# Two-layer macaron transformer with routed experts, token-statistics attention and rotary attention

A Trainium2 kernel in Tile, and a series of changes to it. Each change is traced through the code, then its result is given.

The kernel keeps 16 batches of 512 tokens in SBUF as `x` and runs routed GELU experts, a token-statistics attention and the experts again, then gated ReLU experts, rotary attention and the ReLU experts again. Tokens are sorted by expert with indirect DMAs into `rows_in`, processed in blocks of 256 rows, and gathered from `rows_out` with an accumulating DMA. Generators such as `stats` and `gates` are stepped in turn by `abreast`, so their code interleaves. Buffers come from tagged rings: `mi` has two PSUM banks in the first phase, and `lane_ring` names the slots of up to six lanes. The scheduler derives the semaphores from the accesses to each tile, and a slot is reused only after its last reader.

## The inputs

The reference program's inputs, by name, type and shape:

~~~text
L0_attn_x: float32 [16, 512, 128]
L0_attn_qkv_w: float32 [128, 128]
L0_attn_temp: float32 [16, 1]
L0_attn_out_w: float32 [128, 128]
L0_attn_out_b: float32 [128]
L0_ffn_W1: float32 [4, 128, 512]
L0_ffn_b1: float32 [4, 512]
L0_ffn_W2: float32 [4, 512, 128]
L0_ffn_b2: float32 [4, 128]
L0_ffn_Wg: float32 [128, 4]
L0_ffn_bg: float32 [4]
L1_attn_w_qkv: float32 [128, 384]
L1_attn_w_proj: float32 [128, 128]
L1_attn_b_proj: float32 [128]
L1_ffn_expert_sel: float32 [32, 128]
L1_ffn_keys: float32 [32, 128, 64]
L1_ffn_values: float32 [32, 64, 128]
~~~

## The kernel

This version passes the check below.

~~~python
from contextlib import ExitStack
import concourse.bass as bass
import concourse.tile as tile
from concourse import mybir
from concourse._compat import with_exitstack
from concourse.masks import make_identity
F32 = mybir.dt.float32
F32R = mybir.dt.float32r
BF16 = mybir.dt.bfloat16
I32 = mybir.dt.int32
AF = mybir.ActivationFunctionType
ALU = mybir.AluOpType
AX = mybir.AxisListType
PSUM = bass.MemoryType.PSUM
DRAM = bass.MemoryType.DRAM
P = 128
NB = 16
T = 4
N = T * P
H = 16
HD = 8
E0, NC0 = 4, 4
E1, NC1 = 32, 16
UE = P // E1
TOPK = 4
LN_EPS = 1e-5
SCALE = HD**-0.5
HR = 3 * HD
KS = 4 * HR
KM = KS + 8
NKZ = 4
VS = 16
BLK = 256
BT = BLK // P
GROUPS = (((0, 4), (4, 10), (10, 16)), ((0, 4), (4, 10), (10, 16)))
XG = 9
GM = max(b - a for k in GROUPS for a, b in k)
MAXBLK = GM * N // BLK + E0 - 1
RING = 5
AHEAD = 2
CLEAR = 3
PAIR = 1
GATES = 4
STATS = 6
FILL = 1
LEAD_IN = 11
LEAD = 24
BANKS_GELU = {"p1": 3, "p2": 2, "acc": 1, "mi": 2}
BANKS = {"p1": 3, "p2": 3, "acc": 1, "mi": 1}
SHARED = {"pr0": "hs", "pr1": "hh", "onl": "rb", "stage": "hh", "rope": "hl"}
@with_exitstack
def macaron(ctx: ExitStack, tc: tile.TileContext, a: dict, out: bass.AP):
    nc = tc.nc
    vec, act, gps, sync = nc.vector, nc.scalar, nc.gpsimd, nc.sync
    const = ctx.enter_context(tc.tile_pool(name="const", bufs=1))
    work = ctx.enter_context(tc.tile_pool(name="work", bufs=1))
    dram = ctx.enter_context(tc.tile_pool(name="dram", bufs=1, space=DRAM))
    pools = {"work": work, "const": const}
    banks = {}
    def share_psum(**bufs):
        if banks:
            pools["psum_stack"].close()
        stack = pools["psum_stack"] = ctx.enter_context(ExitStack())
        pools["ps"] = stack.enter_context(tc.tile_pool(name="ps", bufs=1, space=PSUM, reuse_waits="tile"))
        banks.update(bufs)
    share_psum(**BANKS_GELU)
    def psum(tag, shape=(P, N), dtype=F32):
        return pools["ps"].tile(list(shape), dtype, tag=tag, name=tag, bufs=banks[tag])
    def sb(tag, shape=(P, N), dtype=F32, bufs=1, pool="work"):
        return pools[pool].tile(list(shape), dtype, tag=SHARED.get(tag, tag), name=tag, bufs=bufs)
    def bc(ap, shape):
        return ap.to_broadcast(list(shape))
    def mm(out_, lhsT, rhs, start, stop):
        nc.tensor.matmul(out_, lhsT=lhsT, rhs=rhs, start=start, stop=stop)
    def mm3(out_, w, xs, start=True, stop=True):
        mm(out_, w[1], xs[0], start, False)
        mm(out_, w[0], xs[1], False, False)
        mm(out_, w[0], xs[0], False, stop)
    x = []
    def load_x(b):
        xb = const.tile([P, T, P], F32, tag=f"x{b}", name=f"x{b}")
        sync.dma_start(out=xb, in_=a["x"][b].rearrange("(p t) d -> p t d", t=T))
        x.append(xb)
    def held(name, shape, src, dtype=F32, pool="const"):
        t = sb(name, shape, dtype, pool=pool)
        sync.dma_start(out=t, in_=src)
        return t
    def split(name, cols, src, pool="const"):
        parts = [sb(name + p, (P, cols), F32R, pool=pool) for p in "hl"]
        for c in range(0, cols, N):
            w = min(N, cols - c)
            st = sb("stage", bufs=RING)[:, :w]
            sync.dma_start(out=st, in_=src[:, c : c + w])
            hi, lo = (p[:, c : c + w] for p in parts)
            act.copy(hi, st)
            vec.tensor_tensor(lo, st, hi, ALU.subtract)
        return parts
    def swap_pool(old, new, side):
        if old:
            stacks[old].close()
        stacks[new] = ctx.enter_context(ExitStack())
        pools[new] = stacks[new].enter_context(
            tc.tile_pool(name=new, bufs=1, side=side, reuse_waits="tile")
        )
    stacks = {}
    swap_pool(None, "lanes", "left")
    swap_pool(None, "early", "right")
    for b in range(*GROUPS[0][0]):
        load_x(b)
    ident = const.tile([P, P], F32, tag="ident", name="ident")
    make_identity(nc, ident)
    identb = const.tile([P, P], BF16, tag="identb", name="identb")
    vec.tensor_copy(identb, ident)
    identr = const.tile([P, P], F32R, tag="identr", name="identr")
    vec.tensor_copy(identr, ident)
    mhalf = const.tile([P, T], F32, tag="mhalf", name="mhalf")
    gps.memset(mhalf, -0.5)
    wg = held("wg", (P, E0), a["wg"])
    bg = held("bg", (P, E0), a["bg"])
    rank = held("rank", (P, E0), a["rank"])
    below = held("below", (P, P), a["below"], BF16)
    ones = held("ones", (P, P), a["ones"], BF16)
    onesf = held("onesf", (P, T * NB), a["onesf"])
    starts = held("starts", (P, MAXBLK), a["starts"])
    b1 = held("b1", (P, NC0, E0), a["b1"])
    b2 = held("b2", (P, E0), a["b2"])
    b2h = const.tile([P, E0], F32, tag="b2h", name="b2h")
    vec.tensor_scalar(b2h, b2, 0.5, None, ALU.mult)
    zero = sb("yrow", (P, BLK), bufs=2, pool="early")
    vec.memset(zero, 0.0)
    nblk = lambda k, g: (GROUPS[k][g][1] - GROUPS[k][g][0]) * N // BLK + E0 - 1
    rows_in, rows_out = [], []
    for g in range(max(len(k) for k in GROUPS)):
        n = max(nblk(k, g) for k in range(2) if g < len(GROUPS[k]))
        rows_in.append(dram.tile([n * BLK, P], F32, tag=f"rin{g}", name=f"rin{g}"))
        rows_out.append(dram.tile([n * BLK, P], F32, tag=f"rout{g}", name=f"rout{g}"))
    def clear(g, lo, hi):
        sync.dma_start(
            out=rows_in[g][lo * BLK : hi * BLK, :].rearrange("(p r) d -> p r d", p=P),
            in_=bc(zero.rearrange("p (r d) -> p r d", d=P)[:, :1, :], (P, (hi - lo) * BLK // P, P)),
        )
    w1s = sb("w1s", (P, E0, 2, NC0 * P), F32R, pool="early")
    def stash(e):
        st = sb("stage", bufs=RING)
        sync.dma_start(out=st, in_=a["w1"][e])
        act.copy(w1s[:, e, 0, :], st)
        vec.tensor_tensor(w1s[:, e, 1, :], st, w1s[:, e, 0, :], ALU.subtract)
    def normed(bs, who, where, eng=None):
        most, *small = {"s": (PAIR, F32, 4, "lanes"), "g": (GATES, F32, 3, "early")}.get(who, (1, F32, 2))
        n = len(bs)
        st = sb(who + "st", (P, most, T, 6), F32, 1, *small[2:])
        mv = sb(who + "mv", (P, most, T, 2), *small)
        for i, b in enumerate(bs):
            for t in range(T):
                vec.bn_stats(st[:, i, t, :], x[b][:, t, :])
                vec.bn_aggr(mv[:, i, t, :], st[:, i, t, :])
        rs = sb(who + "rs", (P, most, T), *small)
        vec.tensor_scalar(rs[:, :n, :], mv[:, :n, :, 1], LN_EPS, None, ALU.add)
        gps.tensor_tensor(rs[:, :n, :], rs[:, :n, :], bc(mhalf[:, None, :], (P, n, T)), ALU.pow)
        yield
        xns = []
        for i, b in enumerate(bs):
            tag, bufs, pool = where(i)
            xn = sb(tag, (P, T, P), bufs=bufs, pool=pool)
            for t in range(T):
                (eng or vec).tensor_scalar(
                    xn[:, t, :], x[b][:, t, :], mv[:, i, t, 0:1], rs[:, i, t : t + 1], ALU.subtract, ALU.mult
                )
            xns.append(xn)
        return xns
    def turned(xn, ring="mi"):
        tp = psum(ring, xn.shape)
        for t in range(xn.shape[1]):
            nc.tensor.transpose(tp[:, t, :], xn[:, t, :], ident)
        return tp.rearrange("p t d -> p (t d)")
    def halves(tp, tags, bufs=1, pool="work"):
        xh = sb(tags[0], tp.shape, F32R, bufs, pool)
        act.copy(xh, tp)
        xl = sb(tags[1], tp.shape, F32R, bufs, pool)
        vec.tensor_tensor(xl, tp, xh, ALU.subtract)
        return xh, xl
    def add_back(b, yt, ring="mi"):
        tp = psum(ring, (P, T, P))
        for t in range(T):
            nc.tensor.transpose(tp[:, t, :], yt[:, t * P : (t + 1) * P], ident)
        vec.tensor_tensor(x[b], tp, x[b], ALU.add)
    def abreast(gens):
        gens = list(gens)
        while gens:
            gens = [g for g in gens if next(g, StopIteration) is not StopIteration]
            yield
    def staggered(gens):
        gens, live = list(gens), []
        while gens or live:
            live += gens[:1]
            del gens[:1]
            live = [g for g in live if next(g, StopIteration) is not StopIteration]
            yield
    groups = {}
    rows = {}
    def gates(k, g, bs, ring=lambda i: ("xf", GATES, "early")):
        lo, hi = GROUPS[k][g]
        if bs[0] == lo:
            groups[k, g] = {"oh": sb("oh", (P, T * GM, E0), BF16, bufs=4, pool="early")}
        oh = groups[k, g]["oh"]
        xns = yield from normed(bs, "g", lambda i: ("xg", XG, "early"))
        yield
        yield from abreast(
            gate(k, g, b, xns[i], oh[:, (b - lo) * T : (b - lo + 1) * T, :], ring(i)) for i, b in enumerate(bs)
        )
    def gate(k, g, b, xn, oh, ring):
        rows[k, b] = xn
        xf = sb(ring[0], bufs=ring[1], pool=ring[2])
        act.copy(xf, turned(xn))
        yield
        lp = psum("mi", (P, T, E0))
        for t in range(T):
            mm(lp[:, t, :], xf[:, t * P : (t + 1) * P], wg, True, True)
        lg = sb("lg0", (P, T, E0), bufs=STATS, pool="early")
        vec.tensor_tensor(lg, lp, bc(bg[:, None, :], (P, T, E0)), ALU.add)
        yield
        mx = sb("mx0", (P, T), bufs=STATS, pool="early")
        vec.tensor_reduce(mx, lg, AX.X, ALU.max)
        eq = sb("eq0", (P, T, E0), bufs=STATS, pool="early")
        vec.tensor_tensor(eq, lg, bc(mx[:, :, None], (P, T, E0)), ALU.is_equal)
        rk = sb("rk0", (P, T, E0), bufs=STATS, pool="early")
        vec.tensor_tensor(rk, eq, bc(rank[:, None, :], (P, T, E0)), ALU.mult)
        mr = sb("mr0", (P, T), bufs=STATS, pool="early")
        vec.tensor_reduce(mr, rk, AX.X, ALU.max)
        ins = vec.tensor_tensor(oh, rk, bc(mr[:, :, None], (P, T, E0)), ALU.is_equal)
        groups[k, g].setdefault("chosen", []).append(ins)
    def place(k, g):
        lo, hi = GROUPS[k][g]
        n = (hi - lo) * T
        nb = nblk(k, g)
        oh = groups[k, g]["oh"][:, :n, :]
        flat = oh.rearrange("p n e -> p (n e)")
        cp = psum("mi", (P, 2, n, E0))
        mm(cp[:, 0, :, :].rearrange("p n e -> p (n e)"), ones, flat, True, True)
        mm(cp[:, 1, :, :].rearrange("p n e -> p (n e)"), below, flat, True, True)
        cnt = sb("cnt", (P, T * GM, E0), pool="early")[:, :n, :]
        vec.tensor_copy(cnt, cp[:, 0, :, :])
        off = sb("off", (P, T * GM, E0), pool="early")[:, :n, :]
        vec.tensor_tensor(off, cp[:, 1, :, :], cnt, ALU.subtract)
        cum = sb("cum", (P, E0, T * GM), pool="early")[:, :, :n]
        for e in range(E0):
            vec.tensor_tensor_scan(cum[:, e, :], onesf[:, :n], cnt[:, :, e], 0.0, ALU.mult, ALU.add)
        vec.tensor_tensor(off, off, cum.rearrange("p e n -> p n e"), ALU.add)
        al = sb("al", (P, E0), I32, pool="early")
        vec.tensor_scalar(al, cum[:, :, n - 1], float(BLK - 1), None, ALU.add)
        sh = BLK.bit_length() - 1
        vec.tensor_scalar(al, al, sh, sh, ALU.logical_shift_right, ALU.logical_shift_left)
        alf = sb("alf", (P, E0), pool="early")
        vec.tensor_copy(alf, al)
        st = sb("st", (P, E0), pool="early")
        vec.tensor_tensor_scan(st, onesf[:, :E0], alf, 0.0, ALU.mult, ALU.add)
        vec.tensor_tensor(st, st, alf, ALU.subtract)
        vec.tensor_tensor(off, off, bc(st[:, None, :], (P, n, E0)), ALU.add)
        vec.tensor_tensor(off, off, oh, ALU.mult)
        posf = sb("posf", (P, T * GM), pool="early")[:, :n]
        vec.tensor_reduce(posf, off, AX.X, ALU.add)
        pos = sb("pos", (P, T * GM), I32, bufs=4, pool="early")
        groups[k, g]["placed"] = vec.tensor_copy(pos[:, :n], posf)
        groups[k, g]["pos"] = pos
        ge = sb("ge", (P, MAXBLK, E0), pool="early")[:, :nb, :]
        vec.tensor_tensor(
            ge, bc(starts[:, :nb, None], (P, nb, E0)), bc(st[:, None, :], (P, nb, E0)), ALU.is_ge
        )
        ids = sb("ids", (P, MAXBLK), bufs=2, pool="early")
        vec.tensor_reduce(ids[:, :nb], ge, AX.X, ALU.add)
        idi = sb("idi", (P, MAXBLK), I32, bufs=4, pool="early")
        vec.tensor_scalar(idi[:, :nb], ids[:, :nb], -1.0, None, ALU.add)
        groups[k, g]["ids"] = idi
        vec.tensor_tensor(ge[:, :, : E0 - 1], ge[:, :, : E0 - 1], ge[:, :, 1:], ALU.subtract)
        bp = sb("bp", (P, MAXBLK, NC0 + 1, E0), pool="early")[:, :nb, :, :]
        for c in range(NC0):
            vec.tensor_tensor(bp[:, :, c, :], ge, bc(b1[:, None, c, :], (P, nb, E0)), ALU.mult)
        vec.tensor_tensor(bp[:, :, NC0, :], ge, bc(b2h[:, None, :], (P, nb, E0)), ALU.mult)
        bias = sb("bias", (P, MAXBLK, NC0 + 1), bufs=4, pool="early")
        vec.tensor_reduce(bias[:, :nb, :], bp, AX.X, ALU.add)
        groups[k, g]["bias"] = bias
    def scatter(k, g):
        lo, hi = GROUPS[k][g]
        pos = groups[k, g]["pos"]
        key = f"scatter{k}{g}"
        for b in range(lo, hi):
            for t in range(T):
                i = (b - lo) * T + t
                ins = gps.indirect_dma_start(
                    out=rows_in[g][:, :],
                    out_offset=bass.IndirectOffsetOnAxis(ap=pos[:, i : i + 1], axis=0),
                    in_=rows[k, b][:, t, :],
                    in_offset=None,
                ).ins
                if i:
                    tc.declare_no_dep(ins, group=key, reason="no two tokens have the same position")
                tc.add_to_no_dep_group(key, ins)
                groups[k, g]["sent"] = ins
                yield
    def load_block(k, g, j):
        e = nc.values_load(
            groups[k, g]["ids"][0:1, j : j + 1],
            engines=[mybir.EngineType.SP],
            min_val=0,
            max_val=E0 - 1,
            skip_runtime_bounds_check_because="it counts which of the E0 experts start by then, less one",
        )
        xb = sb("xb", (P, BT, P), bufs=AHEAD + 1, pool="early")
        groups[k, g]["load"] = sync.dma_start(
            out=xb, in_=rows_in[g][j * BLK : (j + 1) * BLK, :].rearrange("(p t) d -> p t d", t=BT)
        )
        w1 = sb("bw1", (P, 2, NC0 * P), F32R, bufs=AHEAD + 1, pool="early")
        sync.dma_start(
            out=w1.bitcast(F32), in_=w1s.bitcast(F32)[:, bass.ds(e, 1), :, :].rearrange("p o k n -> p (o k) n")
        )
        w2 = sb("bw2", (P, NC0 * P), bufs=AHEAD + 1, pool="early")
        sync.dma_start(out=w2, in_=a["w2"][bass.ds(e, 1)].rearrange("o p n -> p (o n)"))
        return halves(turned(xb, "p2"), ("bxh", "bxl"), AHEAD + 1, "early"), (w1[:, 0, :], w1[:, 1, :]), w2
    def block(k, g, j, xs, w1, w2):
        bias = groups[k, g]["bias"]
        acc = psum("acc", (P, BLK))
        for c in range(NC0):
            hp = psum("p1", (P, BLK))
            mm3(hp, [m[:, c * P : (c + 1) * P] for m in w1], xs)
            hs = sb("hs", (P, BLK), bufs=RING)
            act.activation(hs, hp, AF.Gelu, bias=bias[:, j, c : c + 1])
            mm(acc, w2[:, c * P : (c + 1) * P], hs, c == 0, c == NC0 - 1)
        yt = sb("ysT", (P, BT, P), bufs=2, pool="early")
        act.activation(
            yt.rearrange("p t d -> p (t d)"), acc, AF.Identity, bias=bias[:, j, NC0 : NC0 + 1], scale=0.5
        )
        yr = sb("yrow", (P, BT, P), bufs=2, pool="early")
        vec.tensor_copy(yr, turned(yt, "p2").rearrange("p (t d) -> p t d", t=BT))
        sync.dma_start(out=rows_out[g][j * BLK : (j + 1) * BLK, :].rearrange("(p t) d -> p t d", t=BT), in_=yr)
    def blocks(k, g, beside=()):
        n = nblk(k, g)
        due = []
        beside = iter(beside)
        for j in range(n + AHEAD):
            if j < n:
                due.append(load_block(k, g, j))
                with tc.issue_after(groups[k, g]["load"].ins):
                    next(beside, None)
            if j >= AHEAD:
                block(k, g, j - AHEAD, *due.pop(0))
        run(beside)
    def gather(k, g, b):
        pos = groups[k, g]["pos"]
        for t in range(T):
            i = (b - GROUPS[k][g][0]) * T + t
            gps.indirect_dma_start(
                out=x[b][:, t, :],
                out_offset=None,
                in_=rows_out[g][: nblk(k, g) * BLK, :],
                in_offset=bass.IndirectOffsetOnAxis(ap=pos[:, i : i + 1], axis=0),
                compute_op=ALU.add,
            )
    def stats(g, bs, first):
        xns = yield from normed(bs, "s", lambda i: lane_ring(first + i, 0))
        yield
        yield from abreast(stat(*c) for c in zip(bs, xns, range(first, STATS)))
        yield from gates(1, g, bs, lambda i: lane_ring(first + i, 2))
    def lane_ring(lane, i):
        if lane < 2:
            return f"s{i}", 2, "work"
        if lane < 4:
            return ("hh", "hl")[lane - 2], RING, "work"
        return f"f{lane}{i}", 1, "lanes"
    def stat(b, xn, lane):
        def buf(tag, shape=(P, N), dtype=F32):
            if tag in ("s0", "s1", "s2", "s3", "s4"):
                ring, bufs, pool = lane_ring(lane, int(tag[1]))
                return sb(ring, shape, dtype, bufs, pool)
            return sb(tag, shape, dtype, STATS, "lanes")
        tp = turned(xn)
        xh = buf("s1", dtype=F32R)
        act.copy(xh, tp)
        xl = buf("s2", dtype=F32R)
        vec.tensor_tensor(xl, tp, xh, ALU.subtract)
        xs = (xh, xl)
        yield
        wp = psum("mi")
        mm3(wp, wtok, xs)
        wsq = buf("s4")
        ss = buf("ss", (P, 1))
        act.activation(wsq, wp, AF.Square, accum_out=ss)
        w = buf("s3")
        act.copy(w, wp)
        yield
        rn = buf("rn", (P, 1))
        vec.tensor_scalar(rn, ss, 1e-24, None, ALU.max)
        vec.reciprocal(rn, rn)
        hn = buf("hn", (P, H))
        vec.tensor_scalar(hn, headt, rn, None, ALU.mult)
        yield
        sp = psum("mi", (P, T, H))
        for t in range(T):
            mm(sp[:, t, :], wsq[:, t * P : (t + 1) * P], hn, True, True)
        mx = buf("mxs", (P, T))
        vec.tensor_reduce(mx, sp, AX.X, ALU.max)
        ex = buf("exs", (P, T, H))
        vec.tensor_tensor(ex, sp, bc(mx[:, :, None], (P, T, H)), ALU.subtract)
        act.activation(ex, ex, AF.Exp)
        yield
        den = buf("dens", (P, T))
        vec.tensor_reduce(den, ex, AX.X, ALU.add)
        rden = buf("rdens", (P, T))
        vec.reciprocal(rden, den)
        pi = buf("pi", (P, T, H))
        vec.tensor_tensor(pi, ex, bc(rden[:, :, None], (P, T, H)), ALU.mult)
        pix = buf("s0", (P, T * H, HD))
        vec.tensor_copy(pix, bc(pi.rearrange("p t h -> p (t h)")[:, :, None], (P, T * H, HD)))
        yield
        tp = turned(pix.rearrange("p (t h) d -> p t (h d)", t=T))
        pit = buf("s2")
        spi = buf("spi", (P, 1))
        act.activation(pit, tp, AF.Copy, accum_out=spi)
        prod = buf("s1")
        dr = buf("dr", (P, 1))
        vec.scalar_tensor_tensor(prod, pit, 1.0, wsq, ALU.mult, ALU.mult, accum_out=dr)
        rp = buf("rp", (P, 1))
        vec.tensor_scalar(rp, spi, 1e-8, None, ALU.add)
        vec.reciprocal(rp, rp)
        at = buf("at", (P, 1))
        vec.tensor_scalar(at, dr, rp, 1.0, ALU.mult, ALU.add)
        vec.reciprocal(at, at)
        ot = buf("s4")
        vec.scalar_tensor_tensor(ot, w, at, pit, ALU.mult, ALU.mult)
        yield
        yp = psum("mi")
        mm(yp, wout, ot, True, True)
        yt = buf("s1")
        act.activation(yt, yp, AF.Identity, bias=bout, scale=-1.0)
        yield
        add_back(b, yt)
    relu_in = {}
    def relu_prep(b):
        (xn,) = yield from normed((b,), "r", lambda i: ("s0", 2, "work"))
        yield
        tp = turned(xn)
        xs = halves(tp, ("s1", "s2"), 2)
        xf = sb("s4", bufs=2)
        act.copy(xf, tp)
        yield
        lp = psum("mi", (P, T, E1))
        for t in range(T):
            mm(lp[:, t, :], xf[:, t * P : (t + 1) * P], wsel, True, True)
        g = sb("g", (P, T, E1 + TOPK))
        vec.memset(g[:, :, E1:], -1.0)
        act.activation(g[:, :, :E1], lp, AF.Sigmoid)
        yield
        top = sb("top", (P, T, 8))
        rest = sb("rest", (P, T, E1 + TOPK))
        for t in range(T):
            vec.max(top[:, t, :], g[:, t, :E1])
        vec.memset(top[:, :, TOPK:], -1.0)
        yield
        for t in range(T):
            vec.match_replace(rest[:, t, :], top[:, t, :], g[:, t, :], 0.0)
        yield
        gf = sb("gf", (P, T, E1))
        vec.tensor_tensor(gf, g[:, :, :E1], rest[:, :, :E1], ALU.subtract)
        gs = sb("gs", (P, T, 3, E1), BF16)
        vec.tensor_copy(gs[:, :, 0, :], gf)
        vec.tensor_tensor(gf, gf, gs[:, :, 0, :], ALU.subtract)
        vec.tensor_copy(gs[:, :, 1, :], gf)
        vec.tensor_tensor(gs[:, :, 2, :], gf, gs[:, :, 1, :], ALU.subtract)
        yield
        tp = psum("mi", (3 * E1, N), BF16)
        for t in range(T):
            nc.tensor.transpose(tp[:, t * P : (t + 1) * P], gs[:, t, :, :].rearrange("p k e -> p (k e)"), identb)
        gt = sb("gt", (3 * E1, N), BF16)
        act.copy(gt, tp)
        yield
        gp = psum("mi")
        mm(gp, sel1, gt, True, True)
        gate_ = sb("s3", bufs=2)
        act.copy(gate_, gp)
        relu_in[b] = (xs, gate_)
    def relu(b, hurried):
        xs, gate_ = relu_in.pop(b)
        acc = psum("acc")
        for c in range(NC1):
            hp = psum("p1")
            mm3(hp, [w[:, c * P : (c + 1) * P] for w in keys], xs)
            hg = sb("hs", bufs=RING)
            vec.scalar_tensor_tensor(hg, hp, 0.0, gate_, ALU.max, ALU.mult)
            hh = sb("hh", dtype=F32R, bufs=RING)
            act.copy(hh, hg)
            hl = sb("hl", dtype=F32R, bufs=RING)
            (vec if hurried or c % 4 == 3 else gps).tensor_tensor(hl, hg, hh, ALU.subtract)
            mm3(acc, [w[:, c * P : (c + 1) * P] for w in vals], (hh, hl), c == 0, c == NC1 - 1)
            yield
        yt = sb("yt", bufs=2)
        act.activation(yt, acc, AF.Copy, scale=0.5)
        add_back(b, yt, "p2")
    def store(b):
        sync.dma_start(out=out[b].rearrange("(p t) d -> p t d", t=T), in_=x[b])
    pads = {}
    def make_pads():
        swap_pool("early", "late", "right")
        late = pools["late"]
        pat = late.tile([P, 4], F32, tag="pat", name="pat")
        sync.dma_start(out=pat, in_=a["pat"])
        for i in range(2):
            t = late.tile([P, T, H + 1, VS], F32, tag=f"v{i}", name=f"v{i}")
            gps.memset(t, 0.0)
            gps.memset(t[:, :, :, HD : HD + 1], 1.0)
            pads[f"v{i}"] = t
            yield
        for i in range(NKZ):
            for j in range(4):
                t = late.tile([KM, N], F32R, tag=f"kz{i}{j}", name=f"kz{i}{j}")
                gps.memset(t[:KS, :].bitcast(F32), 0.0)
                vec.tensor_copy(t[KS:KM, :], bc(pat[KS:KM, j : j + 1], (KM - KS, N)))
                pads[f"kz{i}{j}"] = t
                yield
    ready = {}
    def attn_prep(b):
        (xn,) = yield from normed((b,), "a", lambda i: ("s0", 2, "work"), eng=gps)
        yield
        xs = halves(turned(xn), ("s4", "s0"), 2)
        yield
        d = ready[b] = {}
        for n in ("q", "k"):
            t12 = []
            for part, tab in ((n, wts["cos"]), (n + "s", wts["sin"])):
                pp = psum("mi")
                mm3(pp, wts[part], xs)
                t = sb("rope", bufs=RING)
                vec.tensor_tensor(t, pp, tab, ALU.mult)
                t12.append(t)
                yield
            f = t12[0]
            gps.tensor_tensor(f, f, t12[1], ALU.add)
            h = sb("qkh", dtype=F32R, bufs=2, pool="late")
            act.copy(h, f)
            lo = sb("qkl", dtype=F32R, pool="late")
            gps.tensor_tensor(lo, f, h, ALU.subtract)
            dt = dram.tile([H, HR, N], F32, tag=f"{n}d", name=f"{n}d", bufs=2)
            for i, s in enumerate((h, h, lo) if n == "q" else (h, lo, h)):
                gps.dma_start(out=dt[:, i * HD : (i + 1) * HD, :], in_=s.bitcast(F32))
            d[n] = dt
            yield
        vp = pads[f"v{b % 2}"]
        wv = wts["v"]
        vps = psum("mi", (P, T, P))
        for t in range(T):
            tok = slice(t * P, (t + 1) * P)
            mm(vps[:, t, :], xs[1][:, tok], wv[0], True, False)
            mm(vps[:, t, :], xs[0][:, tok], wv[1], False, False)
            mm(vps[:, t, :], xs[0][:, tok], wv[0], False, True)
        for t in range(T):
            act.copy(vp[:, t, :H, :HD], vps[:, t, :].rearrange("p (h d) -> p h d", d=HD))
    units = {}
    def load_unit(u):
        b, g = divmod(u, 4)
        d = ready[b]
        qt = sb("qt", (KM, N), F32R, bufs=NKZ, pool="late")
        sync.dma_start(out=qt[:KS, :].bitcast(F32), in_=d["q"][4 * g : 4 * g + 4].rearrange("h r n -> (h r) n"))
        kz = []
        for j in range(4):
            t = pads[f"kz{u % NKZ}{j}"]
            sync.dma_start(out=t[HR * j : HR * (j + 1), :].bitcast(F32), in_=d["k"][4 * g + j])
            kz.append(t)
        units[u] = qt, kz
    def maxima(u):
        qt, kz = units[u]
        mneg = sb("mneg", (P, T, 4), bufs=3, pool="late")
        for t in range(T):
            for j in range(4):
                sp = psum("p1")
                mm(sp, qt[:KS, t * P : (t + 1) * P], kz[j][:KS, :], True, True)
                vec.tensor_reduce(mneg[:, t, j : j + 1], sp, AX.X, ALU.max, negate=True)
                if t < T - 1 or j < 3:
                    yield
        mh = sb("mh", (P, T, 4, 2), F32R, bufs=3, pool="late")
        vec.tensor_copy(mh[:, :, :, 0], mneg)
        vec.tensor_tensor(mh[:, :, :, 1], mneg, mh[:, :, :, 0], ALU.subtract)
        tp = psum("mi", (8, N), F32R)
        for t in range(T):
            nc.tensor.transpose(tp[:, t * P : (t + 1) * P], mh[:, t, :, :].rearrange("p j k -> p (j k)"), identr)
        act.copy(qt[KS:KM, :], tp)
        yield
    behind = []
    accs = {}
    def score(u, kt, j):
        qt, kz = units[u]
        sp = psum("p2")
        mm(sp, kz[j][:KM, kt * P : (kt + 1) * P], qt[:KM, :], True, True)
        pr = sb(f"pr{kt % 2}", bufs=RING)
        act.activation(pr, sp, AF.Exp, scale=SCALE)
        behind.append((u, kt, j, pr))
    def products(od):
        four = behind[:4]
        del behind[:4]
        u, kt = four[0][:2]
        b, g = divmod(u, 4)
        if kt == 0:
            accs[u] = psum("acc")
        acc = accs[u]
        with tc.manual_schedule(engines={mybir.EngineType.PE}):
            for *_, j, pr in reversed(four):
                vh = pads[f"v{b % 2}"][:, kt, 4 * g + j : 4 * g + j + 2, :].rearrange("p h d -> p (h d)")
                mm(acc[32 * j : 32 * j + 32, :], vh, pr, kt == 0, kt == T - 1)
        if kt == T - 1:
            os = sb("os", bufs=2, pool="late")
            act.copy(os, accs.pop(u))
            act.dma_start(out=od[b][g], in_=os)
    def attn_end(b, od):
        rows_ = od.rearrange("g (j r) n -> (g j) r n", r=32)
        ov = sb("ov", pool="late")
        gps.dma_start(out=ov, in_=rows_[:, :HD, :])
        den = sb("den", (P, N // HD), pool="late")
        gps.dma_start(out=den, in_=rows_[:, HD, :].rearrange("h (c w) -> h c w", c=HD))
        vec.reciprocal(den, den)
        rd = dram.tile([H, N], F32, tag="rd", name="rd", bufs=2)
        gps.dma_start(out=rd.rearrange("h (c w) -> h c w", c=HD), in_=den)
        rb = sb("rb", pool="late")
        gps.dma_start(out=rb, in_=bc(rd[:, None, :], (H, HD, N)))
        gps.tensor_tensor(ov, ov, rb, ALU.mult)
        oh = sb("onh", dtype=F32R, pool="late")
        act.copy(oh, ov)
        ol = sb("onl", dtype=F32R, pool="late")
        gps.tensor_tensor(ol, ov, oh, ALU.subtract)
        yield
        yp = psum("mi")
        mm3(yp, wts["proj"], (oh, ol))
        yt = sb("yt", bufs=2)
        act.activation(yt, yp, AF.Identity, bias=wts["bproj"])
        yield
        add_back(b, yt)
    def run(gen):
        for _ in gen:
            pass
    def abreast_of(group, most):
        lo, hi = group
        n = -(-(hi - lo) // most)
        cuts = [lo + (hi - lo) * i // n for i in range(n + 1)]
        return [range(p, q) for p, q in zip(cuts, cuts[1:])]
    def relus(hurried=0, after=None, beside=(), from_=0):
        beside = iter(beside)
        run(relu_prep(0))
        yield
        for b in range(NB):
            prep = relu_prep(b + 1) if b + 1 < NB else iter(())
            for _ in relu(b, b < hurried):
                next(prep, None)
                if b >= from_:
                    next(beside, None)
            run(prep)
            if after:
                after(b)
            yield
        run(beside)
    nk = [len(k) for k in GROUPS]
    run(abreast(gates(0, 0, (b,)) for b in range(*GROUPS[0][0])))
    place(0, 0)
    for b in range(GROUPS[0][0][1], NB):
        load_x(b)
    clear(0, 0, rows_in[0].shape[0] // BLK)
    ahead = [gates(0, 1, bs) for bs in abreast_of(GROUPS[0][1], GATES)]
    for i, gen in enumerate(ahead):
        with tc.issue_after(groups[0, 0]["chosen"][1].ins if i == 0 else groups[0, 0]["placed"].ins):
            next(gen)
    run(scatter(0, 0))
    with tc.issue_after(groups[0, 0]["placed"].ins):
        for e in range(E0):
            stash(e)
        for gen in ahead:
            run(gen)
    place(0, 1)
    wtok = split("wtok", P, a["wtok"])
    temp = held("temp", (P, H), a["temp"])
    heads = held("heads", (P, H), a["heads"])
    headt = const.tile([P, H], F32, tag="headt", name="headt")
    vec.tensor_tensor(headt, heads, temp, ALU.mult)
    wout = held("wout", (P, P), a["wout"])
    bout = held("bout", (P, 1), a["bout"])
    wsel = held("wsel", (P, E1), a["wsel"])
    sel1 = held("sel1", (3 * E1, P), a["sel1"], BF16)
    blocks(0, 0, beside=(clear(g, j, min(j + CLEAR, n)) for g in (1, 2) for n in (rows_in[g].shape[0] // BLK,) for j in range(0, n, CLEAR)))
    run(scatter(0, 1))
    for bs in abreast_of(GROUPS[0][2], GATES):
        run(gates(0, 2, bs))
    place(0, 2)
    carry = [scatter(0, 2)]
    for g in range(nk[0]):
        if g == nk[0] - 1:
            run(abreast(carry))
            carry = []
        if g:
            blocks(0, g)
        for bs in abreast_of(GROUPS[0][g], STATS):
            for b in bs:
                gather(0, g, b)
            run(abreast(carry))
            carry = []
            run(abreast(stats(g, bs[i : i + PAIR], i) for i in range(0, len(bs), PAIR)))
        place(1, g)
        carry = [scatter(1, g)]
    run(abreast(carry))
    swap_pool("lanes", "weights", "left")
    keys = split("keys", NC1 * P, a["keys"], pool="weights")
    vals = split("vals", NC1 * P, a["vals"], pool="weights")
    nu, ns = 4 * NB, 64 * NB
    agenda = {}
    wts = {}
    ods = {}
    maxs = (s for u in range(nu) for s in maxima(u))
    taken = 0
    loaded = 0
    def spread(gen, steps):
        for s in steps:
            agenda.setdefault(s, []).append(gen)
    def load_to(n):
        nonlocal loaded
        while loaded < min(n, nu):
            load_unit(loaded)
            loaded += 1
    def take(n):
        nonlocal taken
        while taken < min(n, ns):
            next(maxs, None)
            taken += 1
    def lead_in():
        yield from make_pads()
        for n in ("q", "qs", "k", "ks", "v", "proj"):
            wts[n] = split("w" + n, P, a["w" + n], pool="late")
            yield
        for n, shape in (("bproj", (P, 1)), ("cos", (P, N)), ("sin", (P, N))):
            wts[n] = held(n, shape, a[n], pool="late")
        for b in range(1, NB):
            spread(attn_prep(b), [64 * b - 100 + 4 * i for i in range(9)] + [64 * b - 48])
        for _ in attn_prep(0):
            yield
            yield
        for s in sorted(k for k in agenda if k < 0):
            for gen in agenda[s]:
                next(gen, None)
            yield
        load_to(NKZ - 1)
        yield
        for n in range(0, LEAD, 2):
            take(n + 2)
            yield
    first = relus(FILL, beside=lead_in(), from_=LEAD_IN)
    for g in range(nk[1]):
        if g == nk[1] - 1:
            next(first)
        blocks(1, g)
        if g == nk[1] - 1:
            share_psum(**BANKS)
            for _ in range(FILL):
                next(first)
        with tc.issue_after(groups[1, min(g + 1, nk[1] - 1)]["sent"]):
            for b in range(*GROUPS[1][g]):
                gather(1, g, b)
    run(first)
    for s in range(ns):
        u, n = divmod(s, 16)
        if s % 64 == 0:
            ods[s // 64] = dram.tile([4, P, N], F32, tag="od", name="od", bufs=2)
        score(u, *divmod(n, 4))
        for gen in agenda.get(s, ()):
            next(gen, None)
        if n == 2:
            load_to(u + NKZ)
        take(s + 1 + LEAD)
        if len(behind) > 7:
            products(ods)
            if (s - 7) % 64 == 60:
                spread(attn_end((s - 7) // 64, ods[(s - 7) // 64]), (s + 1, s + 25, s + 28))
        if s == ns - 48:
            second = relus(after=store)
            next(second)
    while behind:
        products(ods)
    end = attn_end(NB - 1, ods[NB - 1])
    next(end)
    for s in sorted(k for k in agenda if k >= ns):
        for gen in agenda[s]:
            next(gen, None)
    next(second)
    run(end)
    run(second)
def _constants():
    import ml_dtypes
    import numpy as np
    f = np.float32
    inv = f(1.0) / f(10000.0) ** (np.arange(0, HD, 2, dtype=f) / f(HD)) * f(3.0)
    ang = np.arange(N, dtype=f)[:, None] * inv[None, :]
    tabs = []
    for v, sign in ((np.cos(ang), 1.0), (np.sin(ang), -1.0)):
        v = v.astype(f).reshape(P, T, HD // 2, 1) * np.array([sign, 1.0], f)
        v = v.reshape(P, T, HD).transpose(2, 1, 0).reshape(HD, N)
        tabs.append(np.tile(v, (H, 1)))
    sel1 = np.zeros((3, E1, P), f)
    for e in range(E1):
        sel1[:, e, e * UE : (e + 1) * UE] = 1.0
    heads = np.zeros((P, H), f)
    heads[np.arange(P), np.arange(P) // HD] = 1.0
    pat = np.zeros((P, 4), f)
    for j in range(4):
        pat[KS + 2 * j : KS + 2 * j + 2, j] = 1.0
    return {
        "cos": tabs[0],
        "sin": tabs[1],
        "below": np.triu(np.ones((P, P), f), 1).astype(ml_dtypes.bfloat16),
        "ones": np.ones((P, P), ml_dtypes.bfloat16),
        "onesf": np.ones((P, T * NB), f),
        "starts": np.tile(np.arange(MAXBLK, dtype=f) * BLK, (P, 1)),
        "sel1": sel1.reshape(3 * E1, P).astype(ml_dtypes.bfloat16),
        "heads": heads,
        "pat": pat,
        "rank": np.tile(np.arange(E0, 0, -1, dtype=f), (P, 1)),
    }
def kernel(**inputs):
    import numpy as np
    import concourse.bacc as bacc
    from concourse.bass_utils import run_bass_kernel_spmd
    v = {k: np.asarray(t) for k, t in inputs.items()}
    wqkv = v["L1_attn_w_qkv"].reshape(P, 3, P)
    swapped = wqkv.reshape(P, 3, P // 2, 2)[:, :, :, ::-1].reshape(P, 3, P)
    laid = {
        "x": v["L0_attn_x"],
        "wtok": v["L0_attn_qkv_w"].T,
        "temp": np.broadcast_to(v["L0_attn_temp"].reshape(1, H), (P, H)),
        "wout": v["L0_attn_out_w"].T,
        "bout": v["L0_attn_out_b"].reshape(P, 1),
        "w1": v["L0_ffn_W1"],
        "b1": v["L0_ffn_b1"].reshape(E0, NC0, P).transpose(2, 1, 0),
        "w2": v["L0_ffn_W2"].reshape(E0, NC0, P, P).transpose(0, 2, 1, 3).reshape(E0, P, NC0 * P),
        "b2": v["L0_ffn_b2"].T,
        "wg": v["L0_ffn_Wg"],
        "bg": np.broadcast_to(v["L0_ffn_bg"].reshape(1, E0), (P, E0)),
        "wq": wqkv[:, 0],
        "wqs": swapped[:, 0],
        "wk": wqkv[:, 1],
        "wks": swapped[:, 1],
        "wv": wqkv[:, 2],
        "wproj": v["L1_attn_w_proj"],
        "bproj": v["L1_attn_b_proj"].reshape(P, 1),
        "wsel": v["L1_ffn_expert_sel"].T,
        "keys": v["L1_ffn_keys"].reshape(E1, P, NC1, UE).transpose(1, 2, 0, 3).reshape(P, NC1 * P),
        "vals": v["L1_ffn_values"].reshape(E1, NC1, UE, P).transpose(0, 2, 1, 3).reshape(P, NC1 * P),
        **_constants(),
    }
    nc = bacc.Bacc("TRN2", target_bir_lowering=False, num_devices=1)
    arrays, aps = {}, {}
    for name, t in laid.items():
        t = np.ascontiguousarray(t)
        arrays[f"in_{name}"] = t
        aps[name] = nc.dram_tensor(f"in_{name}", t.shape, mybir.dt.from_np(t.dtype), kind="ExternalInput").ap()
    out = nc.dram_tensor("out", (NB, N, P), F32, kind="ExternalOutput").ap()
    with tile.TileContext(nc, schedule_with_timeline_sim=True) as tc:
        macaron(tc, aps, out)
    r = run_bass_kernel_spmd(nc, [arrays], core_ids=[0])
    return r.results[0]["out"]
~~~

## The check

Each version is built for the chip and then run in the instruction-level simulator with its race detector on. The run must end, and the outputs must be finite and agree with the reference within bounds. A version can fail by a data race (a PSUM bank conflict among them), a semaphore race, a deadlock, NaN or inf, wrong values, a read of memory that it has not written, or a refusal by the build. The simulator fills memory that was never written with NaN and refuses most reads of bytes that still belong to an earlier tile. Tile gives a tile its slot at its first write; tiles of one tag take their slots in the order in which the code first writes them, while other ready work may be reordered; a deadlock over slots is found when the kernel is built.

## Change 1, to the kernel above

~~~diff
--- before.py
+++ after.py
@@ -216,16 +216,16 @@
         lp = psum("mi", (P, T, E0))
         for t in range(T):
             mm(lp[:, t, :], xf[:, t * P : (t + 1) * P], wg, True, True)
-        lg = sb("lg0", (P, T, E0), bufs=STATS, pool="early")
+        lg = sb("lg0", (P, T, E0), bufs=GATES, pool="early")
         vec.tensor_tensor(lg, lp, bc(bg[:, None, :], (P, T, E0)), ALU.add)
         yield
-        mx = sb("mx0", (P, T), bufs=STATS, pool="early")
+        mx = sb("mx0", (P, T), bufs=GATES, pool="early")
         vec.tensor_reduce(mx, lg, AX.X, ALU.max)
-        eq = sb("eq0", (P, T, E0), bufs=STATS, pool="early")
+        eq = sb("eq0", (P, T, E0), bufs=GATES, pool="early")
         vec.tensor_tensor(eq, lg, bc(mx[:, :, None], (P, T, E0)), ALU.is_equal)
-        rk = sb("rk0", (P, T, E0), bufs=STATS, pool="early")
+        rk = sb("rk0", (P, T, E0), bufs=GATES, pool="early")
         vec.tensor_tensor(rk, eq, bc(rank[:, None, :], (P, T, E0)), ALU.mult)
-        mr = sb("mr0", (P, T), bufs=STATS, pool="early")
+        mr = sb("mr0", (P, T), bufs=GATES, pool="early")
         vec.tensor_reduce(mr, rk, AX.X, ALU.max)
         ins = vec.tensor_tensor(oh, rk, bc(mr[:, :, None], (P, T, E0)), ALU.is_equal)
         groups[k, g].setdefault("chosen", []).append(ins)
@@ -295,7 +295,6 @@
                 if i:
                     tc.declare_no_dep(ins, group=key, reason="no two tokens have the same position")
                 tc.add_to_no_dep_group(key, ins)
-                groups[k, g]["sent"] = ins
                 yield
     def load_block(k, g, j):
         e = nc.values_load(
@@ -385,7 +384,7 @@
         ss = buf("ss", (P, 1))
         act.activation(wsq, wp, AF.Square, accum_out=ss)
         w = buf("s3")
-        act.copy(w, wp)
+        vec.tensor_copy(w, wp)
         yield
         rn = buf("rn", (P, 1))
         vec.tensor_scalar(rn, ss, 1e-24, None, ALU.max)
@@ -679,6 +678,9 @@
     bout = held("bout", (P, 1), a["bout"])
     wsel = held("wsel", (P, E1), a["wsel"])
     sel1 = held("sel1", (3 * E1, P), a["sel1"], BF16)
+    def gathered(k, g):
+        for b in range(*GROUPS[k][g]):
+            gather(k, g, b)
     blocks(0, 0, beside=(clear(g, j, min(j + CLEAR, n)) for g in (1, 2) for n in (rows_in[g].shape[0] // BLK,) for j in range(0, n, CLEAR)))
     run(scatter(0, 1))
     for bs in abreast_of(GROUPS[0][2], GATES):
@@ -753,9 +755,7 @@
             share_psum(**BANKS)
             for _ in range(FILL):
                 next(first)
-        with tc.issue_after(groups[1, min(g + 1, nk[1] - 1)]["sent"]):
-            for b in range(*GROUPS[1][g]):
-                gather(1, g, b)
+        gathered(1, g)
     run(first)
     for s in range(ns):
         u, n = divmod(s, 16)
~~~

The change cuts the rings `lg0`, `mx0`, `eq0`, `rk0` and `mr0` from six buffers to four, moves the copy of `wp` into `w` to the vector engine, and drops the `issue_after` on `sent` around the last gathers. Two things are to be checked: whether six gates abreast can always get slots in the shortened rings, and whether each `gather` still follows the writes of `rows_out` it reads.

Group 1 holds six batches and `PAIR` is 1, so six `gate` generators step together. Their `xf` tiles come from `lane_ring(first + i, 2)`: two slots of `s2`, one each in `hh` and `hl`, then `f42` and `f52`. No `xf` waits for another gate, so all six transposes leave the two `mi` banks and the `lp` tiles follow. Four `lg` tiles fill `lg0`, and `lp` five and six hold both banks until `lg` one and two are released. Their readers, the `mx` reduce and the `eq` compare, need no PSUM. `rk` then releases `eq`, and the last `is_equal` releases `rk` and `mr`. Every wait for a slot of `lg0`, `mx0`, `eq0`, `rk0` or `mr0` points to an earlier gate.

`block` writes `rows_out[g][j * BLK : (j + 1) * BLK, :]` and `gather` reads `rows_out[g][: nblk(k, g) * BLK, :]`, 11 blocks for group 0 and 15 for the others. Both name one DRAM tile, so the read depends on every write through a semaphore. `sent` was a DMA into `rows_in`; it ordered the gpsimd queue and carried none of this data.

Verdict: it passes the check.

Result: the version passed the check.

## Change 2, on top of change 1

~~~diff
--- before.py
+++ after.py
@@ -39,7 +39,7 @@
 RING = 5
 AHEAD = 2
 CLEAR = 3
-PAIR = 1
+PAIR = 3
 GATES = 4
 STATS = 6
 FILL = 1
@@ -216,16 +216,16 @@
         lp = psum("mi", (P, T, E0))
         for t in range(T):
             mm(lp[:, t, :], xf[:, t * P : (t + 1) * P], wg, True, True)
-        lg = sb("lg0", (P, T, E0), bufs=GATES, pool="early")
+        lg = sb("lg0", (P, T, E0), bufs=STATS, pool="early")
         vec.tensor_tensor(lg, lp, bc(bg[:, None, :], (P, T, E0)), ALU.add)
         yield
-        mx = sb("mx0", (P, T), bufs=GATES, pool="early")
+        mx = sb("mx0", (P, T), bufs=STATS, pool="early")
         vec.tensor_reduce(mx, lg, AX.X, ALU.max)
-        eq = sb("eq0", (P, T, E0), bufs=GATES, pool="early")
+        eq = sb("eq0", (P, T, E0), bufs=STATS, pool="early")
         vec.tensor_tensor(eq, lg, bc(mx[:, :, None], (P, T, E0)), ALU.is_equal)
-        rk = sb("rk0", (P, T, E0), bufs=GATES, pool="early")
+        rk = sb("rk0", (P, T, E0), bufs=STATS, pool="early")
         vec.tensor_tensor(rk, eq, bc(rank[:, None, :], (P, T, E0)), ALU.mult)
-        mr = sb("mr0", (P, T), bufs=GATES, pool="early")
+        mr = sb("mr0", (P, T), bufs=STATS, pool="early")
         vec.tensor_reduce(mr, rk, AX.X, ALU.max)
         ins = vec.tensor_tensor(oh, rk, bc(mr[:, :, None], (P, T, E0)), ALU.is_equal)
         groups[k, g].setdefault("chosen", []).append(ins)
@@ -358,7 +358,7 @@
         xns = yield from normed(bs, "s", lambda i: lane_ring(first + i, 0))
         yield
         yield from abreast(stat(*c) for c in zip(bs, xns, range(first, STATS)))
-        yield from gates(1, g, bs, lambda i: lane_ring(first + i, 2))
+        yield from gates(1, g, bs)
     def lane_ring(lane, i):
         if lane < 2:
             return f"s{i}", 2, "work"
~~~

The change runs the `stats` lanes in threes, restores six buffers to the five gate rings, and lets the gates inside `stats` take `xf` from its own ring of `GATES` buffers. Two things are to be checked: whether `smv`, `srs` and `sst` serve two trios in flight, and whether six gates abreast can pass through `xf` and the two `mi` banks without a circular wait.

`normed` gives `smv` and `srs` four buffers of three batches each, and `sst` one. Six batches make two generators, so two `smv` and two `srs` tiles are live. The second trio's `bn_stats` waits for the first trio's `bn_aggr`, which needs only an `smv` slot. This place holds.

`gates(1, g, bs)` now takes the default ring `("xf", GATES, "early")`, four slots. In group 1 both trios reach `gate` in the same step, so the code writes six transposes to `mi` and then six `lp` tiles. `act.copy(xf, turned(xn))` empties a bank only when `xf` has a slot. Gates one to four copy and hold all four `xf` slots until their `lp` matmuls have read them. Transposes five and six then fill both `mi` banks, and their copies wait for an `xf` slot. The next `mi` tile in order is `lp` of gate one, which waits for a bank. `xf` five needs that `lp`, the `lp` needs a bank, and both banks need `xf` five or six: none of four slots and none of two banks can free. The six `lg0` buffers come after `lp` and cannot help.

Verdict: it deadlocks.

Result: the version deadlocked.

~~~text
DeadlockException: Deadlock detected!
Tile g_8268 (needed by I-8269, InstMemset from kernel.py::448) is waiting for a slot of tag 'g' (without tag= or offset=, a tile's tag is its name) of pool 'work' (bufs=1); all of that tag's slots are held by g_7350.
Tile mi_3852 (needed by I-3853, InstMatmult from kernel.py::74) is waiting for a slot of tag 'mi' (without tag= or offset=, a tile's tag is its name) of pool 'ps' (bufs=2); all of that tag's slots are held by mi_3839, mi_3846.
Tile xf_3838 (needed by I-3844, InstTensorCopy from kernel.py::214) is waiting for a slot of tag 'xf' (without tag= or offset=, a tile's tag is its name) of pool 'early' (bufs=4); all of that tag's slots are held by xf_3810, xf_3817, xf_3824, xf_3831.
[cut]
~~~

## Change 3, on top of change 1

~~~diff
--- before.py
+++ after.py
@@ -39,7 +39,7 @@
 RING = 5
 AHEAD = 2
 CLEAR = 3
-PAIR = 1
+PAIR = 2
 GATES = 4
 STATS = 6
 FILL = 1
@@ -216,16 +216,16 @@
         lp = psum("mi", (P, T, E0))
         for t in range(T):
             mm(lp[:, t, :], xf[:, t * P : (t + 1) * P], wg, True, True)
-        lg = sb("lg0", (P, T, E0), bufs=GATES, pool="early")
+        lg = sb("lg0", (P, T, E0), bufs=STATS, pool="early")
         vec.tensor_tensor(lg, lp, bc(bg[:, None, :], (P, T, E0)), ALU.add)
         yield
-        mx = sb("mx0", (P, T), bufs=GATES, pool="early")
+        mx = sb("mx0", (P, T), bufs=STATS, pool="early")
         vec.tensor_reduce(mx, lg, AX.X, ALU.max)
-        eq = sb("eq0", (P, T, E0), bufs=GATES, pool="early")
+        eq = sb("eq0", (P, T, E0), bufs=STATS, pool="early")
         vec.tensor_tensor(eq, lg, bc(mx[:, :, None], (P, T, E0)), ALU.is_equal)
-        rk = sb("rk0", (P, T, E0), bufs=GATES, pool="early")
+        rk = sb("rk0", (P, T, E0), bufs=STATS, pool="early")
         vec.tensor_tensor(rk, eq, bc(rank[:, None, :], (P, T, E0)), ALU.mult)
-        mr = sb("mr0", (P, T), bufs=GATES, pool="early")
+        mr = sb("mr0", (P, T), bufs=STATS, pool="early")
         vec.tensor_reduce(mr, rk, AX.X, ALU.max)
         ins = vec.tensor_tensor(oh, rk, bc(mr[:, :, None], (P, T, E0)), ALU.is_equal)
         groups[k, g].setdefault("chosen", []).append(ins)
~~~

The change groups the `stats` lanes in pairs and gives `lg0`, `mx0`, `eq0`, `rk0` and `mr0` six buffers again. Two things are to be checked: whether `lane_ring` gives the three pairs slots for `xn` and `xf` that free without a circular wait through `mi`, and whether `smv`, `srs`, `gmv` and `grs` hold each pair's statistics until their last read.

Six batches form three generators with `first` 0, 2 and 4. `xn` lies in two slots of `s0`, in `hh`, in `hl`, and in `f40` and `f50`; `xf` lies in two slots of `s2`, in `hh`, in `hl`, and in `f42` and `f52`. In `s2`, `f42` and `f52`, `xf` takes a slot left by `pit`, whose last reader is the instruction that writes `ot`. In `hh` and `hl` a lane turns through five buffers, and `xf` is its eleventh tile, so it needs nothing beyond `pix`, which the second transposes have read. All these readers need only `mi` tiles that precede the gate's transposes, so each copy into `xf` empties its bank. Six `lp` tiles then drain into six `lg0` buffers.

`smv` and `srs` have four buffers and `gmv` and `grs` three, against three pairs. `mv[:, i, t, 0:1]` and `rs[:, i, t : t + 1]` are last read by the `tensor_scalar` that writes `xn`, one step later, and their slots stay held until then. The single `sst` and `gst` pass on after each pair's `bn_aggr`, which needs no later tile.

Verdict: it passes the check.

Result: the version passed the check.

## Change 4, on top of change 3

~~~diff
--- before.py
+++ after.py
@@ -39,7 +39,7 @@
 RING = 5
 AHEAD = 2
 CLEAR = 3
-PAIR = 2
+PAIR = 3
 GATES = 4
 STATS = 6
 FILL = 1
@@ -696,9 +696,8 @@
         for bs in abreast_of(GROUPS[0][g], STATS):
             for b in bs:
                 gather(0, g, b)
-            run(abreast(carry))
+            run(abreast([stats(g, bs[i : i + PAIR], i) for i in range(0, len(bs), PAIR)] + carry))
             carry = []
-            run(abreast(stats(g, bs[i : i + PAIR], i) for i in range(0, len(bs), PAIR)))
         place(1, g)
         carry = [scatter(1, g)]
     run(abreast(carry))
~~~

The change runs the `stats` lanes in threes and steps the carried `scatter` alongside them, where it previously ran to its end first. Two things are to be checked: whether the nine `xg` buffers keep every row tile until its `scatter` has read it without a circular wait, and whether two trios of lanes can share the `lane_ring` slots and the two `mi` banks.

An `xg` tile is held until the four DMAs of its batch in `scatter`. In group 0 the carried `scatter(0, 2)` has six tiles and the gates write four; in group 1 `scatter(1, 0)` has four and the gates write six. Each makes ten tiles for nine buffers. `abreast` emits one DMA a round: `stats` normalises in rounds 1 and 2, runs `stat` in rounds 3 to 10 and writes `xg` in round 12. The oldest batch's DMAs stand in rounds 1 to 4 and read only `pos` and `xg`, both already written, so the tenth tile waits on earlier work alone. In group 2 `run(abreast(carry))` empties the carry first.

The trios have `first` 0 and 3, hence lanes 0 to 5. In each segment that uses `mi`, up to six tiles pass its two banks into slots already left: `pit` takes what the `wp` matmuls released, `yt` what `prod` or an older tile of its lane left, `xf` what `pit` or an older tile of its lane left. `exs` and `lg0` have six buffers. No reader of a bank waits for a later `mi` tile, so both trios proceed.

Verdict: it passes the check.

Result: the version passed the check.

## Change 5, on top of change 1

~~~diff
--- before.py
+++ after.py
@@ -39,7 +39,7 @@
 RING = 5
 AHEAD = 2
 CLEAR = 3
-PAIR = 1
+PAIR = 3
 GATES = 4
 STATS = 6
 FILL = 1
~~~

The change raises `PAIR` from one to three, so that `stats` normalises and gates up to three batches per generator. Two things are to be checked: whether six gates can drain their `mi` tiles through the four buffers of `lg0`, `mx0`, `eq0`, `rk0` and `mr0`, and whether the `sst`, `smv` and `srs` tiles sized by `PAIR` stay valid for both trios.

In groups 1 and 2 two trios step in lockstep, and the code writes six transposes and then six `lp` tiles to two `mi` banks. Each `xf` lies in its lane's own place, `s2` twice, `hh`, `hl`, `f42` and `f52`, so every transpose drains and `lp` one gets a bank. `lg` one to four fill `lg0`, while `lp` five and six hold both banks and wait for `lg` one and two. Those are released by the `mx` reduce and the `eq` compare, which use no `mi` tile. `mx0`, `eq0`, `rk0` and `mr0` start with four free slots, and each is released by the next vector instructions of the same gate, ending at `is_equal`. The chain runs forward only.

`sst` is one buffer of three batches: the second trio's first `bn_stats` waits for the twelve `bn_aggr` of the first. `smv` and `srs` have four buffers for two trios and stay held until `tensor_scalar` writes `xn`. Group 0 splits as three and one; there `mv[:, :n, :, 1]` and `rs[:, :n, :]` with `n` equal to 1 touch only the written part.

Verdict: it passes the check.

Result: the version passed the check.

## Change 6, on top of change 5

~~~diff
--- before.py
+++ after.py
@@ -198,19 +198,17 @@
             yield
     groups = {}
     rows = {}
-    def gates(k, g, bs, ring=lambda i: ("xf", GATES, "early")):
+    def gates(k, g, bs):
         lo, hi = GROUPS[k][g]
         if bs[0] == lo:
             groups[k, g] = {"oh": sb("oh", (P, T * GM, E0), BF16, bufs=4, pool="early")}
         oh = groups[k, g]["oh"]
         xns = yield from normed(bs, "g", lambda i: ("xg", XG, "early"))
         yield
-        yield from abreast(
-            gate(k, g, b, xns[i], oh[:, (b - lo) * T : (b - lo + 1) * T, :], ring(i)) for i, b in enumerate(bs)
-        )
-    def gate(k, g, b, xn, oh, ring):
+        yield from abreast(gate(k, g, b, xn, oh[:, (b - lo) * T : (b - lo + 1) * T, :]) for b, xn in zip(bs, xns))
+    def gate(k, g, b, xn, oh):
         rows[k, b] = xn
-        xf = sb(ring[0], bufs=ring[1], pool=ring[2])
+        xf = sb("xf", bufs=GATES, pool="early")
         act.copy(xf, turned(xn))
         yield
         lp = psum("mi", (P, T, E0))
@@ -358,7 +356,7 @@
         xns = yield from normed(bs, "s", lambda i: lane_ring(first + i, 0))
         yield
         yield from abreast(stat(*c) for c in zip(bs, xns, range(first, STATS)))
-        yield from gates(1, g, bs, lambda i: lane_ring(first + i, 2))
+        yield from gates(1, g, bs)
     def lane_ring(lane, i):
         if lane < 2:
             return f"s{i}", 2, "work"
@@ -696,9 +694,8 @@
         for bs in abreast_of(GROUPS[0][g], STATS):
             for b in bs:
                 gather(0, g, b)
-            run(abreast(carry))
+            run(abreast([stats(g, bs[i : i + PAIR], i) for i in range(0, len(bs), PAIR)] + carry))
             carry = []
-            run(abreast(stats(g, bs[i : i + PAIR], i) for i in range(0, len(bs), PAIR)))
         place(1, g)
         carry = [scatter(1, g)]
     run(abreast(carry))
~~~

The change makes every gate take `xf` from one ring of `GATES` buffers instead of a lane's slot, and steps the carried `scatter` alongside `stats`. Two things are to be checked: whether six gates abreast can obtain `xf` slots while their transposes and `lp` tiles share two `mi` banks, and whether `xg` slots are released by the interleaved `scatter` before `gates` needs them.

`gate` now takes `xf = sb("xf", bufs=GATES, pool="early")`, four slots for every caller, while `BANKS_GELU` gives `mi` two banks. Group 0 has four gates and fits. In group 1 the two trios reach `gate` in the same round, so the order on `mi` is six `turned` tiles and then six `lp` tiles. Batches 4 to 7 copy their transposes and occupy the four `xf` slots; each slot frees when its batch's `lp` matmuls have read it. The transposes of batches 8 and 9 take both banks, and `act.copy(xf, turned(xn))` for batch 8 waits for a slot. `lp` of batch 4 is next on `mi` and waits for a bank. Batch 8 therefore waits for `lp` of batch 4, which waits for a bank that only the `xf` copies of batches 8 and 9 can empty.

`xg` takes no part. In group 1 four old tiles and six new ones meet nine buffers, and the oldest batch's four DMAs stand in rounds 1 to 4, before `xg` is written in round 12. The circle through `xf` and `mi` stops the build.

Verdict: it deadlocks.

Result: the version deadlocked.

~~~text
DeadlockException: Deadlock detected!
Tile g_8268 (needed by I-8269, InstMemset from kernel.py::446) is waiting for a slot of tag 'g' (without tag= or offset=, a tile's tag is its name) of pool 'work' (bufs=1); all of that tag's slots are held by g_7350.
Tile mi_3843 (needed by I-3844, InstMatmult from kernel.py::74) is waiting for a slot of tag 'mi' (without tag= or offset=, a tile's tag is its name) of pool 'ps' (bufs=2); all of that tag's slots are held by mi_3827, mi_3834.
Tile xf_3826 (needed by I-3832, InstTensorCopy from kernel.py::212) is waiting for a slot of tag 'xf' (without tag= or offset=, a tile's tag is its name) of pool 'early' (bufs=4); all of that tag's slots are held by xf_3798, xf_3805, xf_3812, xf_3819.
[cut]
~~~
